# A change to a kernel

A Trainium2 kernel in raw Bass. Each change is traced through the code before it is run; then its result is given, and at the end why.

## The kernel

This version passes the check below. Parts that the changes do not touch are left out, as marked.

~~~python
import concourse.bass as bass
from concourse import mybir
from contextlib import ExitStack
FP32 = mybir.dt.float32
FP32R = mybir.dt.float32r
BF16 = mybir.dt.bfloat16
I32 = mybir.dt.int32
U32 = mybir.dt.uint32
ALU = mybir.AluOpType
ACT = mybir.ActivationFunctionType
AX = mybir.AxisListType
EPS = 1e-5
P = 128
def build(nc, x, adj, nodemask, weight, w_ih, w_hh, b_ih, b_hh, gate_w, gate_b, w1, b1, w2, b2, gamma, beta, out):
    B, N, D = x.shape
    L = weight.shape[0]
    E, _, F = w1.shape
    K = 2
    C = N // P
    FC = F // P
    T = B * N
    S = 2
    G = B // S
    ST = S * L
    ROW = D + 2
    REGION = T + P
    TILES = (K * T + E * (P - 1)) // P
# ... lines 28 to 33 stand in the diff
    dispatched = nc.dram_tensor("dispatched", [E * REGION + P, ROW], FP32, kind="Internal").ap()
    result = nc.dram_tensor("result", [K * T, D], FP32, kind="Internal").ap()
    ctx = ExitStack()
    with ctx:
        def sb(name, shape, dt=FP32):
            return ctx.enter_context(nc.sbuf_tensor(name, shape, dt))
        def sem(name):
            return ctx.enter_context(nc.semaphore(name))
        ident = sb("ident", [P, P])
# ... lines 43 to 46 left out
        dest = sb("dest", [P, B * C, K], I32)
        pad = sb("pad", [P, ROW])
        rows = sb("rows", [2 * 3 + B * C, P])
        cols = sb("cols", [P, 2 * 3 + B * C])
# ... lines 51 to 62 left out
        x1 = sb("x1", [P, B * C, D])
        norm2_all = sb("norm2_all", [P, B * C, 2])
        base_e = sb("base_e", [P, E])
        adj_raw = [sb(f"adj_raw{s}", [P, C, N]) for s in range(S)]
        edges_all = sb("edges_all", [P, S * C * N], FP32R)
        edges = [edges_all[:, s * C * N:(s + 1) * C * N].rearrange("p (c n) -> p c n", c=C) for s in range(S)]
        h = [sb(f"h{s}", [P, N]) for s in range(S)]
        halves = sb("halves", [P, S, 4, N], FP32R)
        h_hi, h_lo = ([halves[:, s, i, :] for s in range(S)] for i in (0, 1))
        ht_hi, ht_lo = ([halves[:, s, i, :].rearrange("p (c d) -> p c d", c=C) for s in range(S)] for i in (2, 3))
        agg_hi = sb("agg_hi", [P, N], FP32R)
        agg_lo = sb("agg_lo", [P, N], FP32R)
        r_sb = sb("r_sb", [P, N])
        z_sb = sb("z_sb", [P, N])
        n_sb = sb("n_sb", [P, N])
        t_sb = sb("t_sb", [P, N])
        d_sb = sb("d_sb", [P, N])
        xn = [sb(f"xn{s}", [P, C, D]) for s in range(S)]
# ... lines 81 to 86 left out
        payload = [sb(f"payload{s}", [P, C, K, ROW]) for s in range(S)]
        xfT = sb("xfT", [P, N])
# ... lines 89 to 91 left out
        chosen = sb("chosen", [P, C, K])
        onehot = sb("onehot", [P, C, K, E])
        both = sb("both", [P, C * E], BF16)
        margin = [sb(f"margin{s}", [P, C, K]) for s in range(S)]
        place = sb("place", [P, C, E])
        picked = sb("picked", [P, C, K, E])
        slots_f = sb("slots_f", [P, C, K])
# ... lines 99 to 104 stand in the diff
        tile_end = sb("tile_end", [P, E])
        no_more = sb("no_more", [P, E])
        ended = sb("ended", [P, 2, E])
        ended_tiles = sb("ended_tiles", [P, 2, E])
        tile_expert = sb("tile_expert", [P, 2])
# ... lines 110 to 116 stand in the diff
        bias_lo = bias_raw
        two_rows = sb("two_rows", [P, P], FP32R)
        b1_parts = edges_all
# ... lines 120 to 134 stand in the diff
        weight_raw = [r_sb[:, l * D:(l + 1) * D] for l in range(4)] + [z_sb[:, 0:D]]
        weightT = [n_sb[:, l * D:(l + 1) * D] for l in range(4)] + [z_sb[:, D:2 * D]]
        w_ih_raw = t_sb[:, 0:3 * D].rearrange("p (g e) -> p g e", g=3)
        w_hh_raw = xfT[:, 0:3 * D].rearrange("p (g e) -> p g e", g=3)
        w_ihT = d_sb[:, 0:3 * D]
        raw = [payload[0][:, :, :, :].rearrange("p c k r -> p (c k r)")[:, 0:1024],
               payload[1][:, :, :, :].rearrange("p c k r -> p (c k r)")[:, 0:1024]]
        bank = [ctx.enter_context(nc.psum_tensor(f"bank{i}", [P, 512], FP32)) for i in range(8)]
        ps_agg, ps_r, ps_z, ps_in, ps_hn, ps_t, ps_prep, ps_post = bank
        w2_flat = w2_parts[:, :, :, :].rearrange("p c i d -> p (c i d)")
        fused_bank = [ps_t, ps_in, ps_post, ps_r, ps_z]
        post_bank = [ps_post, ps_prep]
        ps_y = bank[0:RING]
        ps_up, ps_hid, ps_down, ps_xs = bank[0:2], bank[2:4], bank[4:6], bank[6:8]
# ... lines 149 to 157 left out
        consts_set = sem("consts_set")
# ... lines 159 to 177 left out
        gate_weight_ready, both_ready, prefix_done, route = (sem(n) for n in ("gate_weight_ready", "both_ready", "prefix_done", "route"))
        slots_ready = sem("slots_ready")
        row_sent = [sem(f"row_sent{s}") for s in range(S)]
        loaded_bias = sem("loaded_bias")
        bias_split_hi, bias_split = sem("bias_split_hi"), sem("bias_split")
# ... lines 183 to 189 stand in the diff
        hid_t_done, hid_hi_ready, hid_lo_ready, down_done, res_part, res_ready = (sem(n) for n in ("hid_t_done", "hid_hi_ready", "hid_lo_ready", "down_done", "res_part", "res_ready"))
        res_sent = [sem(f"res_sent{u}") for u in range(SLOTS)]
        results_in = sem("results_in")
        loaded_y = [sem(f"loaded_y{q}") for q in range(RING)]
        xf_ready, y_ready, y_stats, y_aggr, norm3_ready, rstd3_ready = (sem(n) for n in ("xf_ready", "y_ready", "y_stats", "y_aggr", "norm3_ready", "rstd3_ready"))
# ... lines 195 to 209 left out
            (9, "a"): ["x1"], (9, "b"): ["edges 3"]}
        POST_RSTD, PREP_RSTD = {1: 0, 2: 1}, {2: 0, 8: 1}
        POST_NORM, PREP_NORM = {1: 0, 2: 1}, {3: 0, 9: 1}
        POST_T, POST_GATE, POST_COUNT = {2: 0, 3: 1}, {3: 0, 4: 1}, {4: 0, 6: 1}
# ... lines 214 to 220 stand in the diff
            half = i % (LOADS // 2)
            if i < LOADS // 2:
                return w1.rearrange("e h f -> h e f")[:, half * 4:half * 4 + 4, :]
            return w2.rearrange("e (c p) d -> p (e c) d", p=P)[:, half * 8:half * 8 + 8, :]
# ... lines 225 to 228 left out
        def expert_parts(i):
            half = i % (LOADS // 2)
            if i < LOADS // 2:
                return w1_hi[:, half * 1024:(half + 1) * 1024], w1_lo[:, half * 1024:(half + 1) * 1024]
            return tuple(w2_parts[:, half * 8:half * 8 + 8, part, :] for part in range(2))
        def raw_piece(i):
            return raw[i % 2] if i < LOADS // 2 else raw[i % 2].rearrange("p (a d) -> p a d", d=D)
        def groups(eng, step):
            for k in range(ST):
                step(0, k, True, False)
            with eng.Fori(1, G - 1) as g:
                for k in range(ST):
# ... lines 241 to 249 stand in the diff
            for p in range(PAIRS - SLOTS, PAIRS + 2):
                unit(p, p)
        def loads_until(p, static):
            u = static % SLOTS
            return (p - u) * (2 * 16 // SLOTS) + 2 * 16
        def map_values(eng, values, most):
            _, loaded = nc.values_load_multi_w_load_instructions(
                values, engines=[eng.engine], min_val=0, max_val=most, bass_reorder=False,
                skip_runtime_bounds_check_because="sums of counts from 0 on that the shapes bound, or clipped to these bounds on the chip")
            return loaded
        def tile_values(eng, at, n, most):
            return map_values(eng, tile_map[0:1, bass.ds(at, n)], most)
        def batches(eng, unit):
            first, turns = RING + 1, (B - 3 - (RING + 1)) // RING
            for b in range(-3, first):
                unit(b, b)
            with eng.Fori(0, turns) as i:
                for q in range(RING):
# ... lines 268 to 277 stand in the diff
            sp.dma_start(x1[:, 0:S * C, :], x_rows[:, 0:S * C, :]).then_inc(loaded_x0, 16)
            sp.dma_start(r_sb[:, :].rearrange("p (l e) -> p l e", l=4), weight[0:4, :, :].rearrange("l d e -> d l e")).then_inc(loaded_weights, 16)
            sp.dma_start(weight_raw[4], weight[4, :, :]).then_inc(loaded_weights, 16)
            sp.dma_start(w_ih_raw, w_ih.rearrange("(g f) e -> f g e", f=D)).then_inc(loaded_weights, 16)
            sp.dma_start(w_hh_raw, w_hh.rearrange("(g f) e -> f g e", f=D)).then_inc(loaded_weights, 16)
            for s in range(S):
                sp.dma_start(adj_raw[s][:, :, :], adj[s].rearrange("(c p) j -> p c j", p=P)).then_inc(loaded_adj[s], 16)
            for i in range(2):
                src = w_piece(i)
                sp.dma_start(raw[i][:, :].rearrange("p (a b) -> p a b", a=src.shape[1]), src).then_inc(loaded_raw[i], 16)
            sp.dma_start(x1[:, S * C:, :], x_rows[:, S * C:, :]).then_inc(loaded_x, 16)
            sp.dma_start(gate_w_sb[:, :], gate_w).then_inc(loaded_consts, 16)
            sp.dma_start(bias_raw[:, 0:F], b1).then_inc(loaded_bias, 16)
            sp.dma_start(bias_raw[:, F:F + D], b2).then_inc(loaded_bias, 16)
            sp.wait_ge(consts_set, CONSTS)
            sp.dma_start(dispatched[E * REGION:E * REGION + P, :], pad[:, :]).then_inc(padded, 16)
            for dst, src in ((gate_b_sb, gate_b), (gamma_sb, gamma), (beta_sb, beta)):
                sp.dma_start(dst[:, :], src.rearrange("(a n) -> a n", a=1).to_broadcast([P, src.shape[0]])).then_inc(loaded_consts, 16)
            for i in range(2, LOADS):
                src = w_piece(i)
                sp.wait_ge(experts_split, i - 1)
                sp.dma_start(raw[i % 2][:, :].rearrange("p (a b) -> p a b", a=src.shape[1]), src).then_inc(loaded_raw[i % 2], 16)
            with sp.Fori(1, G) as g:
                for s in range(S):
                    sp.wait_ge(edges_ready[s], g)
                    sp.dma_start(adj_raw[s][:, :, :], adj[bass.ds(g * S + s, 1), :, :].rearrange("b (c p) j -> p (b c) j", p=P)).then_inc(loaded_adj[s], 16)
            sp.wait_ge(bias_zeroed, 2)
# ... lines 305 to 323 stand in the diff
            out_rows = out.rearrange("b (c p) d -> p (b c) d", p=P)
            def move(b, static):
                if static + 3 < B:
                    q = (static + 3) % RING
                    if static >= 1:
                        sp.wait_ge(y_ready, b)
                    for k, dst in enumerate((y0[q], y1[q])):
                        sp.dma_start(dst.rearrange("p (c d) -> p c d", c=C), result_rows[k][:, bass.ds((b + 3) * C, C), :]).then_inc(loaded_y[q], 16)
                if static >= 2:
                    q = (static - 2) % RING
                    sp.wait_ge(final_ready, b - 1)
                    sp.dma_start(out_rows[:, bass.ds((b - 2) * C, C), :], final[q]).then_inc(final_stored[q], 16)
            batches(sp, move)
            for q in range(RING):
                sp.wait_ge(final_stored[q], B // RING * 16)
        @block.gpsimd
        def _(pool):
            pool.memset(ident[:, :], 0.0).then_inc(consts_set, 1)
            pool.memset(ones[:, :], 1.0).then_inc(consts_set, 1)
            pool.memset(lower[:, :], 1.0).then_inc(consts_set, 1)
            pool.memset(exponent[:, :], -0.5).then_inc(consts_set, 1)
            pool.wait_ge(consts_set, 1)
            pool.affine_select(out=ident[:, :], in_=ident[:, :], compare_op=ALU.not_equal, fill=1.0, base=0,
                               pattern=[[-1, P]], channel_multiplier=1).then_inc(ident_ready, 1)
            pool.wait_ge(consts_set, 3)
            pool.affine_select(out=lower[:, :], in_=lower[:, :], compare_op=ALU.is_gt, fill=0.0, base=0,
                               pattern=[[1, P]], channel_multiplier=-1).then_inc(consts_set, 1)
            pool.iota(iota_e[:, :], [[1, E]], base=0, channel_multiplier=0, allow_small_or_imprecise_dtypes=True).then_inc(consts_set, 1)
            pool.iota(base_e[:, :], [[REGION, E]], base=0, channel_multiplier=0, allow_small_or_imprecise_dtypes=True).then_inc(consts_set, 1)
# ... lines 353 to 363 stand in the diff
            def rstd_of(i, summed, norm, powered, ready):
                pool.wait_ge(summed, i + 1)
                pool.tensor_tensor(norm[:, :, 1], norm[:, :, 1], exponent[:, :], ALU.pow).then_inc(powered, 1)
                pool.wait_ge(powered, i + 1)
                pool.tensor_tensor(norm[:, :, 0], norm[:, :, 0], norm[:, :, 1], ALU.mult).then_inc(ready, 1)
            def low_part(s, i):
                pool.wait_ge(h_hi_ready, i + 1)
                pool.tensor_tensor(h_lo[s], h[s][:, :], h_hi[s].bitcast(FP32), ALU.subtract).then_inc(h_lo_ready, 1)
# ... lines 372 to 375 left out
            def send_rows(g, s, half):
                i = post_index(g, s)
                pool.wait_ge(consts_set, 4)
                pool.wait_ge(slots_ready, i + 1)
                pool.wait_ge(gate_weight_ready, i + 1)
                for c in range(half * C // 2, (half + 1) * C // 2):
                    for k in range(K):
                        pool.indirect_dma_start(
                            out=dispatched[:, :],
                            out_offset=bass.IndirectOffsetOnAxis(ap=slots[s][:, c * K + k:c * K + k + 1], axis=0),
                            in_=payload[s][:, c, k, :], in_offset=None).then_inc(row_sent[s], 16)
            def split_lo(i):
                hi, lo = expert_parts(i)
                pool.wait_ge(expert_hi_ready, i + 1)
                pool.tensor_tensor(lo, raw_piece(i), hi.bitcast(FP32), ALU.subtract).then_inc(experts_split, 1)
            def step(g, k, first, last):
# ... lines 392 to 403 left out
                if first and k == LOADS:
# ... lines 405 to 407 left out
                    pool.tensor_tensor(bias_raw[:, :], bias_raw[:, :], bias_hi[:, :].bitcast(FP32), ALU.subtract).then_inc(bias_split, 1)
            def sent(g):
                for s in range(S):
                    pool.wait_ge(row_sent[s], g * C * K * 16)
# ... lines 412 to 416 left out
            pool.wait_ge(z_done, G * ST)
            pool.wait_ge(bias_split, 1)
            pool.memset(b1_parts[:, :].bitcast(FP32), 0.0).then_inc(bias_zeroed, 1)
            sent(G - 1)
            for s in range(S):
                rstd2_of(G - 1, s)
            pool.memset(b2_parts.bitcast(FP32), 0.0).then_inc(bias_zeroed, 1)
# ... lines 424 to 432 stand in the diff
                pool.tensor_tensor(held_pool[:, :], exponent[:, 0:1], exponent[:, 0:1], ALU.add).then_inc(pool_held, 1)
            def send_results(p, static):
                if not 0 <= static < PAIRS:
                    return
                u = static % SLOTS
                pool.wait_ge(res_ready, p + 1)
                hold(p, static)
                for j in range(2):
                    pool.indirect_dma_start(
                        out=result[:, :], out_offset=bass.IndirectOffsetOnAxis(ap=slot[u][:, j, D + 1:D + 2].bitcast(U32), axis=0),
                        in_=res[u][:, j, :], in_offset=None, bounds_check=K * T - 1, oob_is_err=False).then_inc(res_sent[u], 16)
            pairs(pool, send_results)
            for u in range(SLOTS):
                pool.wait_ge(res_sent[u], PAIRS // SLOTS * 2 * 16)
            pool.sem_inc(results_in, 1)
            def norms(b, static):
                if 0 <= static < B:
                    rstd_of(b, norm3_ready, norm3[static % RING], power3_ready, rstd3_ready)
                if 0 <= static + 1 < B:
                    q = (static + 1) % RING
                    pool.tensor_tensor(x_beta[q], x1[:, bass.ds((b + 1) * C, C), :], beta_sb[:, None, :].to_broadcast([P, C, D]), ALU.add).then_inc(x_beta_ready, 1)
            batches(pool, norms)
        @block.tensor
        def _(pe):
# ... lines 457 to 463 left out
            nrow = 2 * 3 + B * C
            pe.transpose(ps_agg[:, 0:nrow], rows[:, :], ident[0:nrow, 0:nrow]).then_inc(w_transposed, 1)
            pe.wait_ge(loaded_weights, 64)
            for i in range(3):
                pe.transpose(ps_in[:, i * D:(i + 1) * D], w_ih_raw[:, i, :], ident[:, :])
                last = pe.transpose(ps_hn[:, i * D:(i + 1) * D], w_hh_raw[:, i, :], ident[:, :])
            for l in range(L):
                last = pe.transpose((ps_r if l < 4 else ps_z)[:, (l % 4) * D:(l % 4 + 1) * D], weight_raw[l], ident[:, :])
# ... lines 472 to 474 left out
            def aggregate(st, g, s):
                pe.wait_ge(ht_hi_ready, st + 1)
                pe.wait_ge(agg_lo_ready, st)
                for c in range(C):
                    pe.matmul(ps_agg[:, :], lhsT=ht_hi[s][:, c, :], rhs=edges[s][:, c, :], start=(c == 0), stop=False)
# ... lines 480 to 490 left out
            def transpose_h(previous, half):
                st, s = previous[:2]
                pe.wait_ge(h_ready, st * 2 + half + 1)
# ... lines 494 to 523 left out
            def step(g, k, first, last):
# ... lines 525 to 531 left out
                if previous:
# ... lines 533 to 539 left out
                    for half in range(2):
                        transpose_h(previous, half)
# ... lines 542 to 572 left out
            pe.wait_ge(x1_ready, G * S - 1)
            for half in range(2):
                transpose_h((G * ST - 1, S - 1), half)
            for s in range(S):
                transpose_post(G - 1, s)
# ... lines 578 to 589 stand in the diff
            near = {}
            def load_experts(p, static):
                low, high = max(static - 2, 0), min(static + 2, PAIRS)
                values = tile_values(pe, p * 2 + 2 * (low - static), 2 * (high - low), E - 1)
                near.clear()
                near.update({low + n: values[2 * n:2 * n + 2] for n in range(high - low)})
            def unit(p, static):
                q = static % 2
                up, hidden, down, rows_in = (0 <= static + ahead < PAIRS for ahead in (0, -1, -2, 2))
# ... lines 599 to 601 left out
                if up:
# ... lines 603 to 605 left out
                    for j in range(2):
                        o = ps_up[q][:, j * F:(j + 1) * F]
                        hi, lo = (xs[q][:, j * P:(j + 1) * P] for xs in (xs_hi, xs_lo))
                        pe.matmul(o, lhsT=two_rows[:, :], rhs=b1_parts[:, bass.ds(e_up[j] * F, F)], start=True, stop=False)
                        pe.matmul(o, lhsT=lo, rhs=w1_hi[:, bass.ds(e_up[j] * F, F)], start=False, stop=False)
                        pe.matmul(o, lhsT=hi, rhs=w1_lo[:, bass.ds(e_up[j] * F, F)], start=False, stop=False)
                        last = pe.matmul(o, lhsT=hi, rhs=w1_hi[:, bass.ds(e_up[j] * F, F)], start=False, stop=True)
                    last.then_inc(up_done, 1)
                if hidden:
# ... lines 615 to 618 left out
                    for j in range(2):
                        for c in range(FC):
                            last = pe.transpose(ps_hid[r][:, (j * FC + c) * P:(j * FC + c + 1) * P], hid[r][:, j, c * P:(c + 1) * P], ident[:, :])
                    last.then_inc(hid_t_done, 1)
                if rows_in:
                    u = (static + 2) % SLOTS
# ... lines 625 to 627 left out
                    for j in range(2):
                        last = pe.transpose(ps_xs[q][:, j * P:(j + 1) * P], slot[u][:, j, 0:D], ident[:, :])
                    last.then_inc(xs_t_done, 1)
                if down:
# ... lines 632 to 634 left out
                    for j in range(2):
                        o = ps_down[q][:, j * 2 * D:(j + 1) * 2 * D]
                        pe.matmul(o[:, 0:D], lhsT=two_rows[:, :], rhs=b2_parts[:, bass.ds(e_down[j] * D, D)], start=True, stop=False, skip_group_check=True)
                        for c in range(FC):
                            hi, lo = (x[q][:, (j * FC + c) * P:(j * FC + c + 1) * P] for x in (hid_hi, hid_lo))
                            at = e_down[j] * (FC * 2 * D) + c * 2 * D
# ... lines 641 to 647 stand in the diff
                    pe.wait_ge(loaded_y[q], (b - q) * (32 // RING) + 32)
                    if static >= RING:
                        pe.wait_ge(yn_ready, b + 1 - RING)
                    pe.matmul(ps_y[q][:, :], lhsT=ident[:, :], rhs=y0[q], start=True, stop=False)
                    pe.matmul(ps_y[q][:, :], lhsT=ident[:, :], rhs=y1[q], start=False, stop=False)
                    pe.wait_ge(xf_ready, b + 1)
                    pe.matmul(ps_y[q][:, :], lhsT=ident[:, :], rhs=xf[q], start=False, stop=True).then_inc(y_ready, 1)
            batches(pe, add_up)
        @block.scalar
        def _(act):
# ... lines 658 to 661 left out
            act.dma_start(rows[6:6 + B * C, :], nodemask.rearrange("b (c p) -> (b c) p", p=P)).then_inc(loaded_rows, 16)
            def prepared(g, s, i):
                act.wait_ge(xn_ready, post_index(g, s) + 1)
                copy(ht_hi[s], xn[s][:, :, :]).then_inc(ht_hi_ready, 1)
# ... lines 666 to 668 left out
            def split_agg(st):
                act.wait_ge(agg_done, st + 1)
                copy(agg_hi[:, :], ps_agg[:, :]).then_inc(agg_hi_ready, 1)
# ... lines 672 to 675 left out
            def prep_norm(g, s):
                i = post_index(g, s)
                act.wait_ge(rstd1_ready, i + 1)
                normalised(lambda c: xn[s][:, c, :], lambda c: x1[:, bass.ds(i * C + c, 1), :], norm1[s]).then_inc(xn_ready, 1)
            def post_norm(g, s):
                i = post_index(g, s)
                act.wait_ge(rstd2_ready, i + 1)
                normalised(lambda c: payload[s][:, c, :, 0:D],
                           lambda c: x1[:, bass.ds(i * C + c, 1), :].to_broadcast([P, K, D]), norm2[s]).then_inc(payload_ready, 1)
            def post_copy(g, s):
                i = post_index(g, s)
                act.wait_ge(post_t_done, i + 1)
                copy(xfT[:, :], post_bank[s][:, :]).then_inc(xfT_ready, 1)
            def gate_weights(g, s):
                i = post_index(g, s)
                act.wait_ge(both_ready, i + 1)
                act.activation(payload[s][:, :, :, D], margin[s][:, :, :], ACT.Sigmoid).then_inc(gate_weight_ready, 1)
            def step(g, k, first, last):
# ... lines 694 to 697 left out
                act.activation(r_sb[:, :], ps_r[:, :], ACT.Sigmoid, bias=bias_rz[:, 0:1]).then_inc(r_ready, 1)
# ... lines 699 to 709 left out
                act.activation(z_sb[:, :], ps_z[:, :], ACT.Sigmoid, bias=bias_rz[:, 1:2]).then_inc(z_ready, 1)
                act.wait_ge(pre_n_ready, st + 1)
                for i in range(2):
                    half = slice(i * N // 2, (i + 1) * N // 2)
                    act.activation(n_sb[:, half], t_sb[:, half], ACT.Tanh, bias=cols[:, 2:3]).then_inc(n_ready, 1)
# ... lines 715 to 739 left out
            split_agg(0)
            groups(act, step)
            for s in range(S):
                post_norm(G - 1, s)
# ... lines 744 to 751 stand in the diff
                    act.wait_ge(up_done, p + 1)
                    if static >= 2:
                        act.wait_ge(hid_t_done, p - 1)
                    act.activation(hid[q], ps_up[q][:, :].rearrange("p (j f) -> p j f", j=2), ACT.Relu).then_inc(hid_ready, 1)
                if 0 <= static - 1 < PAIRS:
# ... lines 757 to 761 left out
                if 0 <= static + 2 < PAIRS:
                    act.wait_ge(xs_t_done, p + 3)
                    copy(xs_hi[q], ps_xs[q][:, 0:2 * P]).then_inc(xs_hi_ready, 1)
            pairs(act, unit)
            def norms(b, static):
                if 0 <= static + 1 < B:
# ... lines 768 to 770 left out
                    for c in range(C):
                        i = (b + 1) * C + c
                        last = act.activation(xf[q][:, c * D:(c + 1) * D], x1[:, bass.ds(i, 1), :], ACT.Identity,
                                              bias=norm2_all[:, bass.ds(i, 1), 0], scale=norm2_all[:, bass.ds(i, 1), 1])
                    last.then_inc(xf_ready, 1)
                if 0 <= static - 1 < B:
# ... lines 777 to 783 left out
        def _(dve):
# ... lines 785 to 787 left out
            def stats(stat, i, ready):
                for c in range(C):
                    v.bn_stats(stat[:, c, :], x1[:, bass.ds(i * C + c, 1), :]).then_inc(ready, 1)
            def moments(stat, norm, stat_ready, aggr_ready, ready, i):
# ... lines 792 to 798 left out
                v.tensor_scalar(norm[:, :, 1], norm[:, :, 1], EPS, None, ALU.add).then_inc(ready, 1)
# ... lines 800 to 810 left out
            def prepared(g, s, i):
                v.wait_ge(ht_hi_ready, i + 1)
                v.tensor_tensor(ht_lo[s], xn[s][:, :, :], ht_hi[s].bitcast(FP32), ALU.subtract).then_inc(ht_lo_ready, 1)
            def split_agg(st):
                v.wait_ge(agg_hi_ready, st + 1)
                v.tensor_tensor(agg_lo[:, :], ps_agg[:, :], agg_hi[:, :].bitcast(FP32), ALU.subtract).then_inc(agg_lo_ready, 1)
# ... lines 817 to 824 left out
            def post_dest(g, s):
                i = post_index(g, s)
                v.wait_ge(payload_ready, i + 1)
                v.tensor_copy(payload[s][:, :, :, D + 1].bitcast(I32), dest[:, bass.ds(i * C, C), :])
                v.tensor_copy(norm2_all[:, bass.ds(i * C, C), :], norm2[s][:, :, :])
            def post_gate(g, s, part):
                i = post_index(g, s)
                done = [ROUTE_STARTS[part]]
                def chain(ins, then_max=False):
                    done[0] += 1
                    ins.then_inc(route, 1)
                    v.wait_ge(route, i * ROUTE_STEPS + done[0])
                    if then_max:
                        v.memset(held[:, :], 0.0)
                if part == 0:
                    v.wait_ge(logits_done, i + 1)
                    chain(v.tensor_tensor(logits[:, :, :], post_bank[s][:, 0:C * E].rearrange("p (c e) -> p c e", c=C),
                                          gate_b_sb[:, None, :].to_broadcast([P, C, E]), ALU.add), True)
                    for c in range(C):
                        last = v.max(top[:, c, :], logits[:, c, :])
                    chain(last, True)
                elif part == 1:
                    v.tensor_tensor(margin[s][:, :, 0], top[:, :, 0], top[:, :, 1], ALU.subtract)
                    v.tensor_tensor(margin[s][:, :, 1], top[:, :, 1], top[:, :, 0], ALU.subtract)
                    for c in range(C):
                        last = v.max_index(top_at[:, c, :], top[:, c, :], logits[:, c, :])
                    chain(last)
                    chain(v.tensor_copy(chosen[:, :, :], top_at[:, :, 0:K]))
                    chain(v.tensor_tensor(onehot[:, :, :, :], iota_e[:, None, None, :].to_broadcast([P, C, K, E]),
                                          chosen[:, :, :, None].to_broadcast([P, C, K, E]), ALU.is_equal))
                    v.tensor_tensor(both[:, :].rearrange("p (c e) -> p c e", c=C), onehot[:, :, 0, :], onehot[:, :, 1, :], ALU.add).then_inc(both_ready, 1)
                elif part == 2:
                    v.wait_ge(prefix_done, i + 1)
                    chain(v.tensor_tensor(place[:, :, :], post_bank[s][:, 0:C * E].rearrange("p (c e) -> p c e", c=C),
                                          base_e[:, None, :].to_broadcast([P, C, E]), ALU.add))
                    chain(v.tensor_tensor(base_e[:, :], post_bank[s][:, C * E:(C + 1) * E], base_e[:, :], ALU.add))
                    for k in range(K):
                        last = v.tensor_tensor(picked[:, :, k, :], onehot[:, :, k, :], place[:, :, :], ALU.mult)
                    chain(last, True)
                else:
                    chain(v.tensor_reduce(slots_f[:, :, :], picked[:, :, :, :], AX.X, ALU.add))
                    v.tensor_copy(slots[s][:, :].rearrange("p (c k) -> p c k", c=C), slots_f[:, :, :]).then_inc(slots_ready, 1)
                assert done[0] == (*ROUTE_STARTS[1:], ROUTE_STEPS)[part]
            def extras(g, k, at, first, last):
                for work in VECTOR_WORK.get((k, at), []):
# ... lines 870 to 874 left out
                    elif name == "edges":
                        if not last:
                            s, half = divmod(n, 2)
# ... lines 878 to 896 left out
            PARTS = ("logits", "chosen", "places", "slots")
            def step(g, k, first, last):
# ... lines 899 to 902 left out
                v.scalar_tensor_tensor(t_sb[:, :], ps_hn[:, :], cols[:, 5:6], r_sb[:, :], ALU.add, ALU.mult).then_inc(rh_done, 1)
                if first and k == 1:
                    v.wait_ge(loaded_x, 16)
                    v.wait_ge(loaded_consts, 64)
                    v.wait_ge(consts_set, CONSTS)
                previous = before(g, k, first, last)
                if previous:
                    pst, ps, pg, last_layer, followed = previous
                    if not last_layer:
                        v.wait_ge(ht_hi_ready, pst + 3)
                        v.tensor_tensor(ht_lo[ps], ps_t[:, :].rearrange("p (c d) -> p c d", c=C), ht_hi[ps].bitcast(FP32), ALU.subtract).then_inc(ht_lo_ready, 1)
# ... lines 914 to 917 left out
                v.tensor_tensor(t_sb[:, :], ps_in[:, :], t_sb[:, :], ALU.add).then_inc(pre_n_ready, 1)
                extras(g, k, "a", first, last)
                for i, half in enumerate(halves_of):
                    v.wait_ge(n_ready, st * 2 + i + 1)
                    v.tensor_tensor(d_sb[:, half], h[s][:, half], n_sb[:, half], ALU.subtract).then_inc(d_ready, 1)
                if not (last and k == ST - 1):
                    split_agg(st + 1)
                for i, half in enumerate(halves_of):
                    v.wait_ge(d_ready, st * 2 + i + 1)
                    v.tensor_tensor(d_sb[:, half], d_sb[:, half], z_sb[:, half], ALU.mult).then_inc(zd_ready, 1)
                for i, half in enumerate(halves_of):
                    v.wait_ge(zd_ready, st * 2 + i + 1)
                    v.tensor_tensor(h[s][:, half], n_sb[:, half], d_sb[:, half], ALU.add).then_inc(h_ready, 1)
# ... lines 931 to 936 left out
            v.tensor_copy(cols[:, :], ps_agg[:, 0:2 * 3 + B * C]).then_inc(bias_ready, 1)
            v.wait_ge(w_transposed, 2)
            v.tensor_copy(w_ihT, ps_in[:, 0:3 * D]).then_inc(w_copied, 1)
            v.tensor_copy(n_sb[:, :], ps_r[:, :]).then_inc(w_copied, 1)
            v.tensor_copy(weightT[4], ps_z[:, 0:D]).then_inc(w_copied, 1)
            v.wait_ge(bias_ready, 1)
            v.tensor_tensor(bias_rz[:, :], cols[:, 0:2], cols[:, 3:5], ALU.add).then_inc(w_copied, 1)
            v.wait_ge(w_hi_ready, 1)
            v.tensor_tensor(w_hh_lo[:, :], ps_hn[:, 0:3 * D], w_hh_hi[:, :].bitcast(FP32), ALU.subtract).then_inc(w_lo_ready, 1)
# ... lines 946 to 948 left out
            for l in range(L):
                v.wait_ge(w_hi_ready, l + 2)
                v.tensor_tensor(w_fused_lo[:, l, :], fused_bank[l][:, 0:3 * D], w_fused_hi[:, l, :].bitcast(FP32), ALU.subtract).then_inc(w_lo_ready, 1)
# ... lines 952 to 954 left out
                    v.wait_ge(loaded_adj[1], 16)
                    make_edges(0, 1, slice(0, C)).then_inc(edges_ready[1], 1)
            split_agg(0)
            groups(v, step)
# ... lines 959 to 991 stand in the diff
                    r = 1 - q
                    v.wait_ge(hid_hi_ready, p)
                    v.tensor_tensor(hid_lo[r], ps_hid[r][:, :], hid_hi[r].bitcast(FP32), ALU.subtract).then_inc(hid_lo_ready, 1)
                if 0 <= static + 2 < PAIRS:
                    v.wait_ge(xs_hi_ready, p + 3)
                    v.tensor_tensor(xs_lo[q], ps_xs[q][:, 0:2 * P], xs_hi[q].bitcast(FP32), ALU.subtract).then_inc(xs_lo_ready, 1)
                if 0 <= static - 2 < PAIRS:
                    u = (static - 2) % SLOTS
                    v.wait_ge(down_done, p - 1)
                    down = ps_down[q][:, :].rearrange("p (j i d) -> p j i d", j=2, i=2)
                    for j in range(2):
                        v.tensor_scalar(res[u][:, j, :], down[:, j, 0, :], slot[u][:, j, D:D + 1], None, ALU.mult).then_inc(res_part, 1)
                    for j in range(2):
# ... lines 1005 to 1011 stand in the diff
                if before:
                    v.wait_ge(yn_ready, b - 1)
                    v.tensor_tensor(final[r], final[r], gamma_sb[:, None, :].to_broadcast([P, C, D]), ALU.mult).then_inc(scaled_ready, 1)
                if now:
# ... lines 1016 to 1025 left out
                if before:
                    v.wait_ge(scaled_ready, b - 1)
                    v.wait_ge(x_beta_ready, b - 1)
                    v.tensor_tensor(final[r], final[r], x_beta[r], ALU.add).then_inc(final_ready, 1)
                if now:
                    v.wait_ge(y_aggr, b + 1)
                    v.tensor_scalar(norm3[q][:, :, 0], norm3[q][:, :, 0], -1.0, None, ALU.mult)
                    v.tensor_scalar(norm3[q][:, :, 1], norm3[q][:, :, 1], EPS, None, ALU.add).then_inc(norm3_ready, 1)
# ... lines 1034 to 1051 left out
~~~

## The check

Each version is built for the chip and then run in the instruction-level simulator with its race detector on. The run must end, and the outputs must be finite and agree with the reference within bounds. A version can fail by a data race, a semaphore race, a deadlock, NaN or inf, wrong values, a read of memory that it has not written, or a refusal by the build. The simulator fills memory that was never written with NaN and refuses most reads of bytes that still belong to an earlier tile.

## Change 1, to the kernel above

~~~diff
--- before.py
+++ after.py
@@ -28,6 +28,7 @@
     SLOTS = 8
     TILES += -TILES % (2 * SLOTS)
     PAIRS = TILES // 2
+    EARLY = (K * (B - S) * N - E * (P - 1)) // P // (2 * SLOTS) * (2 * SLOTS)
     SKIP = 1 << 20
     RING = 4
     LOADS = 8
@@ -99,6 +100,10 @@
         slots = [sb(f"slots{s}", [P, C * K], U32) for s in range(S)]
         region_e = sb("region_e", [P, E])
         tile_at = sb("tile_at", [P, 2])
+        tile_late = sb("tile_late", [P, 2])
+        taken = sb("taken", [P, E + 1])
+        open_e = sb("open_e", [P, E])
+        passed_e = sb("passed_e", [P, E])
         count_i = sb("count_i", [P, E], I32)
         count_f = sb("count_f", [P, E])
         tiles_e = sb("tiles_e", [P, E])
@@ -110,7 +115,9 @@
         tile_first = sb("tile_first", [P, 2])
         tile_row = sb("tile_row", [P, 2])
         clipped = sb("clipped", [P, 2, 2])
-        tile_map = d_sb[0:1, 0:4 * P].bitcast(I32)
+        tile_map = xn[0][0:1, :, :].rearrange("o c d -> o (c d)").bitcast(I32)
+        MAP_ROWS = 2 * P
+        assert EARLY <= P < TILES <= 2 * P
         pad_rows = sb("pad_rows", [1, E], I32)
         bias_raw = sb("bias_raw", [E, F + D])
         bias_hi = sb("bias_hi", [E, F + D], FP32R)
@@ -120,15 +127,15 @@
         b2_parts = halves[:, 0, :, :].rearrange("p i n -> p (i n)")
         assert E * F == S * C * N and E * D == 4 * N
         room = [adj_raw[q][:, 1:4, :].rearrange("p c n -> p (c n)") for q in range(2)]
-        out_room = [payload[q][:, :, :, :].rearrange("p c k r -> p (c k r)") for q in range(2)]
+        out_room = [r_sb, z_sb, n_sb, t_sb]
         slot = [room[u % 2][:, u // 2 * 2 * ROW:(u // 2 + 1) * 2 * ROW].rearrange("p (j r) -> p j r", j=2) for u in range(SLOTS)]
-        res = [out_room[u % 2][:, u // 2 * 2 * D:(u // 2 + 1) * 2 * D].rearrange("p (j d) -> p j d", j=2) for u in range(SLOTS)]
+        res = [out_room[u // 2][:, u % 2 * 2 * D:(u % 2 + 1) * 2 * D].rearrange("p (j d) -> p j d", j=2) for u in range(SLOTS)]
         hid = [adj_raw[q][:, 0, :].rearrange("p (j f) -> p j f", j=2) for q in range(2)]
         xs_hi, xs_lo = ([halves[:, 1, i, q * 2 * P:(q + 1) * 2 * P] for q in range(2)] for i in (0, 1))
         hid_hi = [halves[:, 1, 2, :], agg_hi[:, :]]
         hid_lo = [halves[:, 1, 3, :], agg_lo[:, :]]
         y0, y1 = ([edges_all[:, (k * 4 + q) * N:(k * 4 + q + 1) * N].bitcast(FP32) for q in range(RING)] for k in range(K))
-        xf = [r_sb[:, :], z_sb[:, :], n_sb[:, :], t_sb[:, :]]
+        xf = [h[0][:, :], h[1][:, :], xfT[:, :], d_sb[:, :]]
         x_beta = [adj_raw[0][:, q, :].rearrange("p (c d) -> p c d", c=C) for q in range(RING)]
         final = [adj_raw[1][:, q, :].rearrange("p (c d) -> p c d", c=C) for q in range(RING)]
         norm3 = [sb(f"norm3{q}", [P, C, 2]) for q in range(RING)]
@@ -183,7 +190,6 @@
         bias_zeroed, bias_placed = sem("bias_zeroed"), sem("bias_placed")
         mapping, mapped, map_done, map_ready = sem("mapping"), sem("mapped"), sem("map_done"), sem("map_ready")
         padded = sem("padded")
-        all_sent = sem("all_sent")
         pool_held = sem("pool_held")
         slot_loaded = [sem(f"slot_loaded{u}") for u in range(SLOTS)]
         xs_t_done, xs_hi_ready, xs_lo_ready, up_done, hid_ready = (sem(n) for n in ("xs_t_done", "xs_hi_ready", "xs_lo_ready", "up_done", "hid_ready"))
@@ -214,7 +220,7 @@
         POST_COPY, POST_WEIGHT = {2: 0, 3: 1}, {4: 0, 6: 1}
         SEND = {4: (0, 0), 5: (0, 1), 6: (1, 0), 7: (1, 1)}
         assert S == 2 and ST == 10
-        CONSTS = 15
+        CONSTS = 16
         ROUTE_STARTS = (0, 2, 5, 8)
         ROUTE_STEPS = 9
         def w_piece(i):
@@ -241,9 +247,11 @@
                     step(g, k, False, False)
             for k in range(ST):
                 step(G - 1, k, False, True)
-        def pairs(eng, unit):
+        def pairs(eng, unit, late_map=None):
             for p in range(-2, SLOTS):
                 unit(p, p)
+            if late_map:
+                late_map()
             with eng.Fori(1, PAIRS // SLOTS - 1) as i:
                 for u in range(SLOTS):
                     unit(i * SLOTS + u, SLOTS + u)
@@ -268,10 +276,6 @@
                     unit(i * RING + (first + q), first + q)
             for b in range(first + turns * RING, B + 2):
                 unit(b, b)
-        def pad_regions(eng, half):
-            for e in range(half * E // 2, (half + 1) * E // 2, 2):
-                for row in map_values(eng, pad_rows[0:1, e:e + 2], E * REGION - P):
-                    eng.dma_start(dispatched[bass.ds(row, P), :], pad[:, :]).then_inc(padded, 16)
         @block.sync
         def _(sp):
             x_rows = x.rearrange("b (c p) d -> p (b c) d", p=P)
@@ -305,19 +309,27 @@
             for part, row in ((bias_hi[:, :].bitcast(FP32), 0), (bias_lo[:, :], 32)):
                 for parts, at, width in ((b1_parts, 0, F), (b2_parts, F, D)):
                     sp.dma_start(parts[row:row + 1, :].bitcast(FP32).rearrange("o (e f) -> o e f", e=E), part[:, at:at + width]).then_inc(bias_placed, 16)
-            sp.wait_ge(map_ready, 1)
-            pad_regions(sp, 0)
-            sp.wait_ge(map_ready, 2)
-            sp.wait_ge(padded, (E + 1) * 16)
-            sp.wait_ge(all_sent, 1)
             def load_slots(i, reused):
                 for u in range(SLOTS):
                     if reused:
                         sp.wait_ge(res_sent[u], i * 2 * 16)
-                    for j, row in enumerate(tile_values(sp, i * (2 * SLOTS) + (2 * u + 2 * P), 2, E * REGION)):
+                    for j, row in enumerate(tile_values(sp, i * (2 * SLOTS) + (2 * u + MAP_ROWS), 2, E * REGION)):
                         sp.dma_start(slot[u][:, j, :], dispatched[bass.ds(row, P), :]).then_inc(slot_loaded[u], 16)
+            sp.wait_ge(map_ready, 1)
+            for s in range(S):
+                sp.wait_ge(row_sent[s], (G - 1) * C * K * 16)
             load_slots(0, False)
-            with sp.Fori(1, PAIRS // SLOTS) as i:
+            sp.wait_ge(map_ready, 2)
+            for e in range(0, E, 2):
+                for row in map_values(sp, pad_rows[0:1, e:e + 2], E * REGION - P):
+                    sp.dma_start(dispatched[bass.ds(row, P), :], pad[:, :]).then_inc(padded, 16)
+            with sp.Fori(1, EARLY // (2 * SLOTS)) as i:
+                load_slots(i, True)
+            sp.wait_ge(map_ready, 3)
+            sp.wait_ge(padded, (E + 1) * 16)
+            for s in range(S):
+                sp.wait_ge(row_sent[s], G * C * K * 16)
+            with sp.Fori(EARLY // (2 * SLOTS), PAIRS // SLOTS) as i:
                 load_slots(i, True)
             sp.wait_ge(results_in, 1)
             result_rows = result.rearrange("(k m p) d -> k p m d", k=K, p=P)
@@ -353,11 +365,12 @@
             pool.iota(dest[:, :, :], [[P, B * C], [T, K]], base=0, channel_multiplier=1).then_inc(consts_set, 1)
             pool.iota(region_e[:, :], [[REGION, E]], base=0, channel_multiplier=0, allow_small_or_imprecise_dtypes=True).then_inc(consts_set, 1)
             pool.iota(tile_at[:, :], [[P, 2]], base=0, channel_multiplier=1, allow_small_or_imprecise_dtypes=True).then_inc(consts_set, 1)
+            pool.iota(tile_late[:, :], [[P, 2]], base=-EARLY, channel_multiplier=1, allow_small_or_imprecise_dtypes=True).then_inc(consts_set, 1)
             pool.memset(no_more[:, :], 0.0).then_inc(consts_set, 1)
             pool.memset(pad[:, 0:D + 1], 0.0).then_inc(consts_set, 1)
             pool.memset(pad[:, D + 1:D + 2].bitcast(I32), SKIP).then_inc(consts_set, 1)
             pool.memset(two_rows[:, :].bitcast(FP32), 0.0).then_inc(consts_set, 1)
-            pool.wait_ge(consts_set, 14)
+            pool.wait_ge(consts_set, CONSTS - 1)
             pool.memset(two_rows[0:1, :].bitcast(FP32), 1.0)
             pool.memset(two_rows[32:33, :].bitcast(FP32), 1.0).then_inc(consts_set, 1)
             pool.wait_ge(consts_set, CONSTS)
@@ -424,9 +437,6 @@
             for s in range(S):
                 for half in range(2):
                     send_rows(G - 1, s, half)
-            for s in range(S):
-                pool.wait_ge(row_sent[s], G * C * K * 16)
-            pool.sem_inc(all_sent, 1)
             def hold(n, static):
                 if static:
                     pool.wait_ge(pool_held, n)
@@ -578,12 +588,12 @@
                 if s:
                     count(G - 1, s - 1)
                 gate(G - 1, s)
+                if s == 0:
+                    pe.wait_ge(mapped, 1)
+                    for i in range(2):
+                        last = pe.matmul(ps_agg[0:1, i * EARLY:(i + 1) * EARLY], lhsT=clipped[:, i, 0:1], rhs=ident[:, 0:EARLY], start=True, stop=True)
+                    last.then_inc(map_done, 1)
             count(G - 1, S - 1)
-            pe.wait_ge(mapped, 1)
-            for i in range(2):
-                for j in range(2):
-                    last = pe.matmul(ps_post[0:1, (i * 2 + j) * P:(i * 2 + j + 1) * P], lhsT=clipped[:, i, j:j + 1], rhs=ident[:, :], start=True, stop=True)
-            last.then_inc(map_done, 1)
             pe.wait_ge(map_ready, 2)
             pe.wait_ge(bias_placed, 4 * 16)
             pe.wait_ge(experts_split, LOADS)
@@ -641,7 +651,15 @@
                             last = pe.matmul(o, lhsT=hi, rhs=w2_flat[:, bass.ds(at, 2 * D)], start=False, stop=(c == FC - 1), skip_group_check=True)
                             last = pe.matmul(o[:, 0:D], lhsT=lo, rhs=w2_flat[:, bass.ds(at, D)], start=False, stop=(c == FC - 1), skip_group_check=True)
                     last.then_inc(down_done, 1)
-            pairs(pe, unit)
+            def late_map():
+                pe.wait_ge(mapped, 2)
+                for i in range(2):
+                    at = 2 * P + i * (TILES - EARLY)
+                    pe.matmul(bank[7][0:1, at:at + P - EARLY], lhsT=clipped[:, i, 0:1], rhs=ident[:, EARLY:P], start=True, stop=True)
+                    last = pe.matmul(bank[7][0:1, at + P - EARLY:at + TILES - EARLY], lhsT=clipped[:, i, 1:2], rhs=ident[:, 0:TILES - P], start=True, stop=True)
+                last.then_inc(map_done, 1)
+                pe.wait_ge(map_ready, 3)
+            pairs(pe, unit, late_map)
             def add_up(b, static):
                 if 0 <= static < B:
                     q = static % RING
@@ -744,8 +762,6 @@
                 post_copy(G - 1, s)
             for s in range(S):
                 gate_weights(G - 1, s)
-            act.wait_ge(map_ready, 1)
-            pad_regions(act, 1)
             def unit(p, static):
                 q = static % 2
                 if 0 <= static < PAIRS:
@@ -959,33 +975,54 @@
             post_x1(G - 1, S - 1)
             post_stats(G - 1, S - 1)
             post_moments(G - 1, S - 1)
-            for s in range(S):
-                post_dest(G - 1, s)
-                for part in range(len(PARTS)):
-                    post_gate(G - 1, s, part)
             steps = [0]
             def chain(ins):
                 steps[0] += 1
                 ins.then_inc(mapping, 1)
                 v.wait_ge(mapping, steps[0])
+            def map_tiles(late):
+                at = tile_late if late else tile_at
+                chain(v.tensor_tensor(count_f[:, :], base_e[:, :], region_e[:, :], ALU.subtract))
+                chain(v.tensor_scalar(count_i[:, :], count_f[:, :], float(P - 1 if late else 0), None, ALU.add))
+                chain(v.tensor_scalar(count_i[:, :], count_i[:, :], 7, None, ALU.arith_shift_right))
+                chain(v.tensor_copy(tiles_e[:, :], count_i[:, :]))
+                v.tensor_tensor(passed_e[:, :], tiles_e[:, :], taken[:, 1:E + 1], ALU.subtract)
+                chain(v.tensor_tensor(open_e[:, :], tiles_e[:, :], taken[:, 0:E], ALU.subtract))
+                chain(v.tensor_tensor_scan(tile_end[:, :], open_e[:, :], no_more[:, :], 0.0, ALU.add, ALU.add))
+                chain(v.tensor_tensor(ended[:, :, :], tile_end[:, None, :].to_broadcast([P, 2, E]), at[:, :, None].to_broadcast([P, 2, E]), ALU.is_le))
+                v.tensor_reduce(tile_expert[:, :], ended[:, :, :], AX.X, ALU.add)
+                chain(v.tensor_tensor(ended_tiles[:, :, :], ended[:, :, :], passed_e[:, None, :].to_broadcast([P, 2, E]), ALU.mult))
+                chain(v.tensor_reduce(tile_first[:, :], ended_tiles[:, :, :], AX.X, ALU.add))
+                chain(v.tensor_tensor(tile_first[:, :], at[:, :], tile_first[:, :], ALU.subtract))
+                chain(v.tensor_tensor(tile_first[:, :], tile_first[:, :], taken[:, 0:1].to_broadcast([P, 2]), ALU.add))
+                chain(v.tensor_scalar(tile_first[:, :], tile_first[:, :], float(P), None, ALU.mult))
+                chain(v.scalar_tensor_tensor(tile_row[:, :], tile_expert[:, :], float(REGION), tile_first[:, :], ALU.mult, ALU.add))
+                v.tensor_scalar(clipped[:, 1, :], tile_row[:, :], float(E * REGION), None, ALU.min)
+                v.tensor_scalar(clipped[:, 0, :], tile_expert[:, :], float(E - 1), None, ALU.min).then_inc(mapped, 1)
+                if not late:
+                    chain(v.tensor_tensor(count_f[:, :], tiles_e[:, :], tile_end[:, :], ALU.subtract))
+                    chain(v.tensor_scalar(count_f[:, :], count_f[:, :], float(EARLY), None, ALU.add))
+                    chain(v.tensor_scalar(count_f[:, :], count_f[:, :], 0.0, None, ALU.max))
+                    chain(v.tensor_tensor(taken[:, 0:E], count_f[:, :], tiles_e[:, :], ALU.min))
+            def late_map():
+                map_tiles(True)
+                v.wait_ge(map_done, 2)
+                new = TILES - EARLY
+                v.tensor_copy(tile_map[:, EARLY:TILES], bank[7][0:1, 2 * P:2 * P + new])
+                v.tensor_copy(tile_map[:, MAP_ROWS + EARLY:MAP_ROWS + TILES], bank[7][0:1, 2 * P + new:2 * P + 2 * new]).then_inc(map_ready, 1)
+            chain(v.memset(taken[:, :], 0.0))
+            map_tiles(False)
+            for s in range(S):
+                post_dest(G - 1, s)
+                post_gate(G - 1, s, 0)
+                if s == 0:
+                    v.wait_ge(map_done, 1)
+                    v.tensor_copy(tile_map[:, 0:EARLY], ps_agg[0:1, 0:EARLY])
+                    v.tensor_copy(tile_map[:, MAP_ROWS:MAP_ROWS + EARLY], ps_agg[0:1, EARLY:2 * EARLY]).then_inc(map_ready, 1)
+                for part in range(1, len(PARTS)):
+                    post_gate(G - 1, s, part)
             v.wait_ge(slots_ready, B)
             v.tensor_copy(pad_rows[:, :], base_e[0:1, :]).then_inc(map_ready, 1)
-            chain(v.tensor_tensor(count_f[:, :], base_e[:, :], region_e[:, :], ALU.subtract))
-            chain(v.tensor_scalar(count_i[:, :], count_f[:, :], float(P - 1), None, ALU.add))
-            chain(v.tensor_scalar(count_i[:, :], count_i[:, :], 7, None, ALU.arith_shift_right))
-            chain(v.tensor_copy(tiles_e[:, :], count_i[:, :]))
-            chain(v.tensor_tensor_scan(tile_end[:, :], tiles_e[:, :], no_more[:, :], 0.0, ALU.add, ALU.add))
-            chain(v.tensor_tensor(ended[:, :, :], tile_end[:, None, :].to_broadcast([P, 2, E]), tile_at[:, :, None].to_broadcast([P, 2, E]), ALU.is_le))
-            v.tensor_reduce(tile_expert[:, :], ended[:, :, :], AX.X, ALU.add)
-            chain(v.tensor_tensor(ended_tiles[:, :, :], ended[:, :, :], tiles_e[:, None, :].to_broadcast([P, 2, E]), ALU.mult))
-            chain(v.tensor_reduce(tile_first[:, :], ended_tiles[:, :, :], AX.X, ALU.add))
-            chain(v.tensor_tensor(tile_first[:, :], tile_at[:, :], tile_first[:, :], ALU.subtract))
-            chain(v.tensor_scalar(tile_first[:, :], tile_first[:, :], float(P), None, ALU.mult))
-            chain(v.scalar_tensor_tensor(tile_row[:, :], tile_expert[:, :], float(REGION), tile_first[:, :], ALU.mult, ALU.add))
-            v.tensor_scalar(clipped[:, 1, :], tile_row[:, :], float(E * REGION), None, ALU.min)
-            v.tensor_scalar(clipped[:, 0, :], tile_expert[:, :], float(E - 1), None, ALU.min).then_inc(mapped, 1)
-            v.wait_ge(map_done, 1)
-            v.tensor_copy(tile_map, ps_post[0:1, :]).then_inc(map_ready, 1)
             def unit(p, static):
                 q = static % 2
                 if 0 <= static - 1 < PAIRS:
@@ -1005,7 +1042,7 @@
                         v.wait_ge(res_part, (p - 2) * 2 + j + 1)
                         last = v.scalar_tensor_tensor(res[u][:, j, :], down[:, j, 1, :], slot[u][:, j, D:D + 1], res[u][:, j, :], ALU.mult, ALU.add)
                     last.then_inc(res_ready, 1)
-            pairs(v, unit)
+            pairs(v, unit, late_map)
             def finish(b, static):
                 now, before = 0 <= static < B, 0 <= static - 2 < B
                 q, r = static % RING, (static - 2) % RING
~~~

### Trace

1. The diff in order.
   - `EARLY` is new.
   - New tiles: `tile_late`, `taken`, `open_e`, `passed_e`.
   - `tile_map` moves from `d_sb` to `xn[0]`, with `MAP_ROWS` = 256.
   - `res` moves from `payload` to `r_sb/z_sb/n_sb/t_sb`. `xf` moves to `h[0]`, `h[1]`, `xfT`, `d_sb`.
   - `all_sent` goes and `CONSTS` becomes 16. `pairs` gains a `late_map` hook.
   - SP does all the padding and loads slots in three stages. Pool adds an iota and drops its final `row_sent` waits.
   - PE maps early into `ps_agg` and late into `bank[7]`. ACT drops its padding.
   - DVE gains `map_tiles(late)`, run twice.

2. Shapes. With P=128, `E * F == S * C * N` and `E * D == 4 * N`, and `weight_raw` packs four blocks of D into N, so N=4D. With D=128: N=512, C=4, E=16, F=256. B is not printed. B=16 fits the asserts: T=8192, TILES=143 rounded to 144, PAIRS=72, EARLY=(14336-2032)//128=96. `96 <= 128 < 144 <= 256` holds. The map needs 256+144=400 of the 512 columns in `xn[0]`.

3. Can the early map name a tile that is not full? Before group G-1, 14336 rows are counted. Sixteen floors lose at most 16*127 rows, so at least 96 full tiles exist. `taken` is min(tiles, max(0, EARLY - start)), because `tiles_e - tile_end` is -start. The taken tiles therefore sum to exactly 96.

4. Late arithmetic. For expert x, the sum of `passed_e` over ended experts is open(0..x-1) + taken[0] - taken[x]. Subtracting it from `at` and adding `taken[:, 0:1]` gives taken[x] + (at - start), the right tile. For x=16, `taken[E]` is 0 from `v.memset(taken[:, :], 0.0)`, and the row clips to `E * REGION`, the pad block. `tile_late` is p+128j-96, so lanes below 96 in column 0 go negative, but the matmul takes only `ident[:, EARLY:P]`. Tiles 96..127 come from j=0 and 128..143 from j=1. The arithmetic holds.

5. DVE dependencies. `passed_e` is unchained, but `open_e` follows it on the same engine and is waited for. The Trainium skill's PSUM page calls the VectorE queue strict FIFO, so the later completion covers the earlier one. `tile_expert` is covered likewise. `clipped` is rewritten late only after `v.wait_ge(map_done, 1)`, so PE's early reads are over.

6. Constants. The iota raises the total to 16. `pool.wait_ge(consts_set, CONSTS - 1)` waits for 15 with the final `two_rows` increment left over. DVE waits for `CONSTS` in its first group, before it reads `tile_late`.

7. Could the early map deadlock? DVE issues `map_tiles(False)` before `post_dest(G-1, 0)`, so `mapped`=1 needs nothing that PE issues after its wait for `mapped`. PE runs gate(0), waits for mapped 1, and gives map_done 1. DVE runs part 0, which needs `logits_done` from gate(0), and then waits for map_done. Part 1 then gives `both_ready`, which count(0) would need. No cycle.

8. `ps_agg` is bank 0. DVE's last `split_agg` waited for ACT's copy, then read the bank, all before `mapped`. PE next writes bank 0 in the up stage after `map_ready` 2, and DVE's two copies precede that increment. Closed.

9. Is `xn[0]` free? Its readers on printed lines are ACT's `prepared` copy and DVE's `ht_lo`, which waits for `ht_hi_ready`. The last preparation is for group G-1, before its layers end. Closed on printed lines.

10. Slots load early into `adj_raw`. Could edge building still read there? `make_edges` runs on DVE, and `map_ready` 1 comes after `groups(v, step)`. SP waits for it. `hid` in `adj_raw[q][:, 0, :]` is written after `up_done`, behind PE's wait for `map_ready` 2.

11. Does SP's `wait_ge(row_sent[s], (G - 1) * C * K * 16)` risk being met by group G-1's increments? The DMA page warns of fills from another transfer in flight. Pool runs `sent(G - 1)`, waiting for that same value, before any `send_rows(G - 1, ...)`. The last group's DMAs cannot increment until the earlier ones have landed in full. The threshold is unambiguous even if SP looks late.

12. DRAM overlap. Early loads read rows below the old counts. Group G-1 scatters at or above them, and pads start at the final `base_e`. All are disjoint, so early tiles need no padding. Late loads wait for `map_ready` 3, `padded` 17*16 and the full `row_sent`. SP now issues all 16 pads, so that count is unchanged.

13. The late map in bank 7. That bank is also `ps_xs[1]`, columns 0..255; the late map uses 256..351. Could ACT or DVE be reading it? At p=7, PE transposes pair 9 into bank 7. DVE's unit 7 waits for `xs_hi_ready` 10, reads `ps_xs[1]`, then runs `late_map` and increments `mapped`. ACT's copy and DVE's read have both ended when PE passes `wait_ge(mapped, 2)`. PE then waits for `map_ready` 3 before p=8. No bank conflict; each matmul is a single start/stop one, so cleared bits harm nothing.

14. Late deadlock? DVE's unit 7 needs pair 9 rows and pair 5 down. Pair 9 is tiles 18 and 19, loaded by SP's early loop at i=1 after `res_sent[1]` reaches 32. Pair 1's results come at p=3. SP's loop covers i=1..5 and the last part i=6..8; it waits for `map_ready` 3 only after the early rounds. PE's static reads stop at pair 7, tile 15.

15. Does SP read `tile_map` while DVE writes it late? SP's reads end at 256+95. DVE writes 96..143 and 352..399. Byte ranges are disjoint.

16. `res` and `xf`. Last readers of r/z/n are DVE ops; `t_sb` is read by the Tanh, behind `n_ready`, which DVE waited for. `res` use 512 columns per room. `h`, `xfT` and `d_sb` end their use before the expert phase, and ACT writes `xf` after its pairs. `payload` is no longer reused, which replaces the removed `all_sent` ordering. ACT's dropped `map_ready` wait is covered through PE's `xs_t_done`.

17. Growth is about 200 bytes per partition. Operands are legal: DVE reads PSUM, and Pool's new iota writes SBUF. Hidden waits inside PE and ACT units are not guessed at.

18. The riskiest new access is SP reading `dispatched` while group G-1 still scatters. `sent(G - 1)` before those sends, plus the `row_sent` thresholds, closes it together with step 12's disjoint rows: early loads and group G-1's scatters are not ordered, but touch different rows. Bank 7 is closed by `pe.wait_ge(mapped, 2)`. No fault is found, so a pass is expected; residual risk lies in how unordered later `row_sent` increments are judged.

Verdict before the run: it passes the check (chance of passing: 80 in 100).

### Result

The version passed the check.

## Why change 1 passed

A near version failed with a data race:

~~~text
PsumBankConflict: PSUM bank conflict (core 0): DVE READ(bank6) and the earlier PE WRITE(bank6) both use PSUM bank 6, partitions 0-31, and nothing orders them: the earlier instruction is PE instruction #2741 and engine DVE is only synchronized with PE instructions through #2739.
Prior Instruction I-3166 :  PE Matmult out=[dt.float32@bank6_set+128:[[512, 128], [1, 128]]] in=[dt.float32@ident_set:[[128, 128], [1, 128]], dt.float32@adj_raw0_set+642:[[2048, 128], [1, 128]]] start_tensor_calc=True stop_tensor_calc=True is_transpose=True tile_size=(128, 128) tile_position=(0, 0)  update:S[xs_t_done]++1
[cut]
~~~

From that version to this one:

~~~diff
--- before.py
+++ after.py
@@ -595,5 +595,5 @@
                     last.then_inc(map_done, 1)
             count(G - 1, S - 1)
-            pe.wait_ge(map_ready, 1)
+            pe.wait_ge(map_ready, 2)
             pe.wait_ge(bias_placed, 4 * 16)
             pe.wait_ge(experts_split, LOADS)
~~~

The weakest place is bank 6. `post_bank[1]` is `ps_prep`, bank 6, and `ps_xs[0]` is the same bank. In part 2 for s=1, DVE reads `post_bank[s]` for `place` and `base_e`; PE's first expert work transposes pair 0 into `ps_xs[0]`.

What orders them is `pe.wait_ge(map_ready, 2)`. The change re-aims that count. Before it, 2 followed the whole tile map. Now 1 is the early map, copied before part 1 of s=0, and 2 comes with `pad_rows`, after `v.wait_ge(slots_ready, B)` and so after every routing read of bank 6.

With the near version's `pe.wait_ge(map_ready, 1)`, PE can finish the last count and go on into the transposes while DVE still has bank 6 to read. The message fits: its PE write goes to bank6+128 from `adj_raw0_set+642` (512+130, the j=1 half of `slot[0]`) and increments `xs_t_done`. The DVE instruction is not printed; likely it is one of the two part 2 reads. Those take columns 0 to 79, disjoint from columns 128 to 255. The message's rule is the bank and partitions, and the Trainium skill's PSUM page likewise says that two engines in one bank and quadrant collide whatever the addresses.

On a chip. No chip run of this version is shown, and a pass in the simulator leaves that open.

The trace in hindsight. The pass was reached without testing the decisive pair. Step 8 used `map_ready` 2 only for bank 0 and step 10 only for `hid`; step 13's "No bank conflict" covers bank 7. Bank 6, as `post_bank[1]` against `ps_xs[0]`, was never tested.

Step 16 is too broad in "which replaces the removed `all_sent` ordering". Moving `res` off `payload` does remove the need for that ordering at `payload`, but `all_sent` also gated SP's `load_slots`, and for the late loads SP's own `row_sent` waits at `G * C * K * 16` replace it, as step 12 says.

The recounted numbers hold: EARLY 96, TILES 144, PAIRS 72 for the assumed B=16, late map columns 256 to 351, growth 204 bytes. B is a guess. The pass settles step 18's doubt about `row_sent` for the simulator.

To carry over. When a change renumbers a semaphore's increments, take every kept wait on it and list which reads its value now proves finished, including reads of PSUM banks that the next phase reuses under another name.
